# A change to a kernel

A Trainium2 kernel in raw Bass. Each change is traced through the code before it is run; then its result is given, and at the end why.

## The inputs

From the reference program:

~~~python
kernel_name = 'mk_conv_seq_d1_conv_nhwc128_r2_e515cf'
_drawn_inputs = setup_inputs
def setup_inputs(seed: int=0):
    np.random.seed(seed)
    _w = jnp.asarray
    def _rec_inputs():
        import jax
        import jax.numpy as jnp
        _gk = jax.random.key(seed)
        x = -0.0002928 + 1 * jax.random.normal(jax.random.fold_in(_gk, 1), (8, 32, 32, 64), jnp.float32)
        return x
    x = _rec_inputs()
    def _L0_conv_setup():
        import jax, jax.numpy as jnp
        import numpy as np
        GROUPS = 8
        EPS = 1e-05
        def group_norm(x, gamma, beta):
            B, H, W, C = x.shape
            g = GROUPS
            xg = x.reshape(B, H, W, g, C // g)
            mean = jnp.mean(xg, axis=(1, 2, 4), keepdims=True)
            var = jnp.var(xg, axis=(1, 2, 4), keepdims=True)
            xg = (xg - mean) / jnp.sqrt(var + EPS)
            return gamma * xg.reshape(B, H, W, C) + beta
        key = jax.random.key(seed)
        ks = jax.random.split(key, 6)
        B, H, W, C = (8, 32, 32, 64)
        s = 1.0 / np.sqrt(C)
        return {'x': jax.random.normal(ks[0], (B, H, W, C), jnp.float32), 'gamma': jnp.ones((C,), jnp.float32), 'beta': jnp.zeros((C,), jnp.float32), 'wq': jax.random.normal(ks[1], (C, C), jnp.float32) * s, 'bq': jnp.zeros((C,), jnp.float32), 'wk': jax.random.normal(ks[2], (C, C), jnp.float32) * s, 'bk': jnp.zeros((C,), jnp.float32), 'wv': jax.random.normal(ks[3], (C, C), jnp.float32) * s, 'bv': jnp.zeros((C,), jnp.float32), 'wp': jax.random.normal(ks[4], (C, C), jnp.float32) * s, 'bp': jnp.zeros((C,), jnp.float32)}
    _L0_conv_all = _L0_conv_setup()
    _L0_conv_in = {k: v for k, v in _L0_conv_all.items() if k in ('gamma', 'beta', 'wq', 'bq', 'wk', 'bk', 'wv', 'bv', 'wp', 'bp')}
    del _L0_conv_all
    return {'x': x, 'L0_conv_gamma': _L0_conv_in['gamma'], 'L0_conv_beta': _L0_conv_in['beta'], 'L0_conv_wq': _L0_conv_in['wq'], 'L0_conv_bq': _L0_conv_in['bq'], 'L0_conv_wk': _L0_conv_in['wk'], 'L0_conv_bk': _L0_conv_in['bk'], 'L0_conv_wv': _L0_conv_in['wv'], 'L0_conv_bv': _L0_conv_in['bv'], 'L0_conv_wp': _L0_conv_in['wp'], 'L0_conv_bp': _L0_conv_in['bp']}
def setup_inputs(seed=0):
    import zlib
    import numpy as np
    out = dict(_drawn_inputs(seed))
    spreads = {'L0_conv_gamma': (1.0, 0.2),
     'L0_conv_beta': (0.0, 0.1),
     'L0_conv_bq': (0.0, 0.562),
     'L0_conv_bk': (0.0, 0.8),
     'L0_conv_bv': (0.0, 0.1),
     'L0_conv_bp': (0.0, 0.1)}
    factors = {}
    for name, (base, spread) in spreads.items():
        noise = np.random.default_rng([zlib.crc32(name.encode()), seed]).standard_normal(out[name].shape)
        drawn = base * np.exp(spread * noise) if base else spread * noise
        out[name] = jnp.asarray(drawn.astype(out[name].dtype))
    for name, factor in factors.items():
        out[name] = (out[name] * factor).astype(out[name].dtype)
    return out
~~~

## The kernel

This version passes the check below. Parts that the changes do not touch are left out, as marked.

~~~python
import numpy as np
import concourse.bass as bass
from concourse import mybir
from contextlib import ExitStack
def attention_block(nc, packed_in, x_turned, inverse_rows, out, C):
    fp32 = mybir.dt.float32
    fp32r = mybir.dt.float32r
    ALU = mybir.AluOpType
    ACT = mybir.ActivationFunctionType
    AX = mybir.AxisListType
    BATCH, P, HALF = out.shape
    PIXELS = 2 * HALF
    T = PIXELS // P
    PAIRS = T // 2
    DEN_TILES = 4
    ROWS = P // DEN_TILES
    SQUARE = 32
    SCALE = float(C) ** -0.5
    EPS = 1e-5
    RING = 3
    SUMS = T - 1
    DMA = 16
    COLUMNS = 6
    CONSTS = 2 * P + COLUMNS
    def in_half_of_partitions(row):
        return row.rearrange("(o q) -> o q", o=1).to_broadcast([C, HALF])
    ctx = ExitStack()
    with ctx:
        def sb(name, shape, dt=fp32):
            return ctx.enter_context(nc.sbuf_tensor(name, shape, dt))
        def ps(name, shape):
            return ctx.enter_context(nc.psum_tensor(name, shape, fp32))
        def sem(name):
            return ctx.enter_context(nc.semaphore(name))
# ... lines 35 to 57 left out
        sum_T = sb("sum_T", [P, BATCH])
        minus_mean = sb("minus_mean", [P, BATCH])
        square_sum = sb("square_sum", [P, BATCH])
        var_eps = sb("var_eps", [P, BATCH])
# ... lines 62 to 85 left out
        scores = [ps(f"scores{u}", [P, PIXELS]) for u in range(2)]
        wide = ps("wide", [P, PIXELS])
        attn = ps("attn", [P, HALF])
        misc = ps("misc", [P, HALF])
        consts_loaded = sem("consts_loaded")
        weights_loaded = sem("weights_loaded")
# ... lines 92 to 107 left out
        biases_made = sem("biases_made")
        bias_q_done = sem("bias_q_done")
        key_shift_done = sem("key_shift_done")
        w_vp_made = sem("w_vp_made")
        w_vp_done = sem("w_vp_done")
        bias_out_made = sem("bias_out_made")
        bias_out_done = sem("bias_out_done")
        first_sum_done = sem("first_sum_done")
        sum_T_done = sem("sum_T_done")
        mean_made = sem("mean_made")
        first_mean_done = sem("first_mean_done")
        mean_done = sem("mean_done")
        squares_done = sem("squares_done")
        var_made = sem("var_made")
        var_eps_done = sem("var_eps_done")
        rstd_done = sem("rstd_done")
        first_gain_done = sem("first_gain_done")
# ... lines 125 to 167 left out
        def by_rows(ap):
            return ap.rearrange("p (t r c) -> p r t c", r=2, c=C)
        def turned_by_rows(buffer):
            return buffer.rearrange("p (r k) -> p r k", r=2)[:, :, 0:PAIRS * C].rearrange("p r (t c) -> p r t c", c=C)
        def exists(b):
            return b < BATCH
        def key_block(i):
            return PAIRS - 1 - i // 2
        def flip_of(b, i):
            return (i + 1) % 2 if b == 0 else i % 2
        FIRST_KEY = slice(0, P)
        STEPS = slice(P, HALF)
        MEAN_COL = slice(2 * P, 2 * P + 1)
        SECOND_MEAN_COL = slice(2 * P + 1, 2 * P + 2)
        VAR_COL = slice(2 * P + 2, 2 * P + 3)
        LAST = BATCH - 1
# ... lines 184 to 186 left out
            def load_turned(z):
                sp.dma_start(x_T[z][:, :], x_turned[z]).then_inc(xT_loaded[z], DMA)
            def place_max(p):
                sp.wait_ge(max_turned, DEN_TILES * p)
                if p <= 2:
                    sp.wait_ge(rows_cleared, 2)
                else:
                    sp.wait_ge(scores_made, T * (p - 1))
                for row in (0, C):
                    sp.dma_start(max_rows[p % 2][row:row + 1, :].bitcast(fp32).rearrange("o (t q) -> o t q", t=T),
                                 max_T[p % 2][0:T, :]).then_inc(max_placed[p % 2], DMA)
            def keep_inverse(b):
                sp.wait_ge(inv_turned, DEN_TILES * (b + 1))
                sp.dma_start(inverse_rows[b], inv_T[b % 2][0:T, :]).then_inc(inverse_kept, DMA)
            def spread_inverse(b):
                sp.wait_ge(inverse_kept, DMA * (b + 1))
                if b >= 2:
                    sp.wait_ge(y_mul_done, b - 1)
                for h in range(2):
                    sp.dma_start(inv_all[b % 2][h * C:(h + 1) * C, :],
                                 in_half_of_partitions(inverse_rows[b, h * PAIRS:(h + 1) * PAIRS].rearrange("t p -> (t p)"))
                                 ).then_inc(inverse_spread[b % 2], DMA)
            def store(b):
                sp.wait_ge(y_done, b + 1)
                sp.dma_start(out[b], y_out[b % 2][:, :]).then_inc(y_stored[b % 2], DMA)
# ... lines 212 to 236 left out
        def _(pool):
            def rstd_of(z):
                pool.wait_ge(var_eps_done, z + 1)
                nc.gpsimd.tensor_tensor(rstd[:, z:z + 1], var_eps[:, z:z + 1], minus_half[:, :],
                                        ALU.pow).then_inc(rstd_done, 1)
            def first_steps(s):
                if s == 0:
                    pool.wait_ge(first_xn_done, 1)
                else:
                    pool.wait_ge(xn_done, s)
                nc.gpsimd.tensor_tensor(keyed[s % 2][:, STEPS], xn[s][:, 0:HALF - P], xn[s][:, P:HALF],
                                        ALU.subtract).then_inc(first_steps_done, 1)
            def steps_of_input(z):
                pool.wait_ge(xT_loaded[z], DMA)
                nc.gpsimd.tensor_tensor(x_steps[z - 2][:, :], x_T[z][:, 0:HALF - P], x_T[z][:, P:HALF],
                                        ALU.subtract).then_inc(x_steps_done, 1)
            def split_keys(s):
                pool.wait_ge(key_hi_done, s + 1)
                if s >= RING:
                    pool.wait_ge(scores_made, T * (s - RING + 1))
                nc.gpsimd.tensor_tensor(key_lo[s % RING][:, :], keyed[s % 2][:, :],
                                        key_hi[s % RING][:, :].bitcast(fp32), ALU.subtract).then_inc(key_lo_done, 1)
            def sum_probs(b, i):
                pool.wait_ge(exp_done, T * b + i + 1)
                if i == 1:
                    if b >= 2:
                        pool.wait_ge(den_made, b - 1)
                    so_far = probs[0]
                else:
                    pool.wait_ge(sum_done, SUMS * b + i - 1)
                    so_far = prob_sum[b % 2]
                nc.gpsimd.tensor_tensor(prob_sum[b % 2][:, :], so_far[:, :], probs[i][:, :],
                                        ALU.add).then_inc(sum_done, 1)
# ... lines 270 to 316 left out
        def _(act):
            def sum_turned(z):
                act.wait_ge(xT_loaded[z], DMA)
                if z > 1:
                    act.wait_ge(sum_T_done, z - 1)
                nc.scalar.activation(unused[0][:, :], x_T[z][:, :], ACT.Copy,
                                     accum_out=sum_T[:, z:z + 1]).then_inc(sum_T_done, 1)
            def sum_squares(z):
                if z < 2:
                    act.wait_ge(first_mean_done, z + 1)
                else:
                    act.wait_ge(mean_done, max(z - 2, 1))
                if z > 0:
                    act.wait_ge(squares_done, z)
                nc.scalar.activation(unused[1][:, :], x_T[z][:, :], ACT.Square, bias=minus_mean[:, z:z + 1],
                                     accum_out=square_sum[:, z:z + 1]).then_inc(squares_done, 1)
            def gain_of(s):
                act.wait_ge(rstd_done, s + 1)
                nc.scalar.activation(gain_col[:, s:s + 1], rstd[:, s:s + 1], ACT.Identity,
                                     scale=gamma_col).then_inc(gain_done, 1)
            def round_q(s, x_half, made_in):
                half = slice(x_half * HALF, (x_half + 1) * HALF)
                if x_half == 0:
                    act.wait_ge(q_made, s + 1)
                nc.scalar.activation(q_hi[s % RING][:, half], made_in, ACT.Identity,
                                     bias=bias_q[:, 0:1]).then_inc(q_hi_done, 1)
            def shift_of_image(s):
                if s == 1:
                    act.wait_ge(first_mean_done, 2)
                else:
                    act.wait_ge(mean_done, max(s - 2, 1))
                act.wait_ge(gain_done, s)
                nc.scalar.activation(minus_mean_gain[:, s:s + 1], minus_mean[:, s:s + 1], ACT.Identity,
                                     scale=gain_col[:, s:s + 1]).then_inc(minus_mean_gain_done, 1)
            def normalise(s):
                if s == 1:
                    act.wait_ge(first_mean_done, 2)
                else:
                    act.wait_ge(mean_done, max(s - 2, 1))
                if s <= 2:
                    shift_of_image(s)
                act.wait_ge(minus_mean_gain_done, s)
                nc.scalar.activation(xn[s][:, :], x_T[s][:, :], ACT.Identity, bias=minus_mean_gain[:, s:s + 1],
                                     scale=gain_col[:, s:s + 1]).then_inc(xn_done, 1)
            def round_k(s):
                act.wait_ge(xn_done, s)
                if s >= 2:
                    act.wait_ge(chunk_made, T * (s - 1))
                nc.scalar.activation(k_hi[s % 2][:, :], xn[s][:, :], ACT.Identity,
                                     bias=key_shift[:, 0:1]).then_inc(k_hi_done, 1)
            def shift_first_key(s):
                if s == 0:
                    act.wait_ge(first_xn_done, 1)
                    act.wait_ge(key_shift_done, 1)
                else:
                    act.wait_ge(xn_done, s)
                if s >= 2:
                    act.wait_ge(key_lo_done, s - 1)
                nc.scalar.activation(keyed[s % 2][:, FIRST_KEY], xn[s][:, HALF - P:HALF], ACT.Identity,
                                     bias=key_shift[:, 0:1]).then_inc(first_key_done, 1)
            def scale_steps(s):
                if s < 4:
                    act.wait_ge(first_x_steps_done, s - 1)
                else:
                    act.wait_ge(x_steps_done, s - 3)
                act.wait_ge(key_lo_done, s - 1)
                nc.scalar.activation(keyed[s % 2][:, STEPS], x_steps[s - 2][:, :], ACT.Identity,
                                     scale=gain_col[:, s:s + 1]).then_inc(later_steps_done, 1)
            def round_keys(s):
                act.wait_ge(first_key_done, s + 1)
                if s < 2:
                    act.wait_ge(first_steps_done, s + 1)
                else:
                    act.wait_ge(later_steps_done, s - 1)
                if s >= RING:
                    act.wait_ge(scores_made, T * (s - RING + 1))
                nc.scalar.copy(key_hi[s % RING][:, :], keyed[s % 2][:, :]).then_inc(key_hi_done, 1)
            def copy_values(s, made_in):
                act.wait_ge(values_made, s + 1)
                nc.scalar.copy(values[s][:, :], made_in).then_inc(values_done, 1)
            def copy_values_by_rows(s, made_in):
                act.wait_ge(values_made, s + 1)
                nc.scalar.copy(by_rows(values[s][:, :]), turned_by_rows(made_in)).then_inc(values_done, 1)
            def exp_tile(b, i):
                act.wait_ge(scores_made, T * b + i + 1)
                if b > 0:
                    act.wait_ge(pv_done, T * (b - 1) + i + 1)
                    act.wait_ge(sum_done, SUMS * (b - 1) + max(i, 1))
                nc.scalar.activation(probs[i][:, :], scores[flip_of(b, i)][:, :], ACT.Exp,
                                     scale=SCALE).then_inc(exp_done, 1)
            def copy_attn(b):
                act.wait_ge(pv_done, T * b + T)
                if b >= 2:
                    act.wait_ge(outcome_staged, b - 1)
                nc.scalar.copy(attn_T[b % 2][:, :], attn[:, :]).then_inc(attn_copied, 1)
            def stage_outcome(b):
                act.wait_ge(attn_copied, b + 1)
                act.wait_ge(den_turned, b + 1)
                act.wait_ge(var_eps_done, min(b + 5, BATCH))
                act.wait_ge(mean_done, min(b + 2, BATCH - 3))
                nc.scalar.copy(misc[:, :], attn_T[b % 2][:, :]).then_inc(outcome_staged, 1)
            act.wait_ge(ones_done, 1)
            nc.scalar.activation(table_use[:, :], ones[:, 0:1], ACT.Exp)
            sum_squares(0)
            act.wait_ge(w_qk_made, 1)
            nc.scalar.copy(w_qk[:, :], wide[:, 0:P]).then_inc(w_qk_done, 1)
            sum_turned(1)
            act.wait_ge(w_vp_made, 1)
            act.wait_ge(zeros_done, 1)
            for rows in (slice(0, C), slice(C, P)):
                nc.scalar.copy(w_vp[rows, rows], scores[0][rows, 0:C]).then_inc(w_vp_done, 1)
            sum_squares(1)
            act.wait_ge(q_made, 1)
            act.wait_ge(bias_q_done, 1)
            nc.scalar.activation(q_hi[0][:, 0:P], scores[1][:, 0:P], ACT.Identity,
                                 bias=bias_q[:, 0:1]).then_inc(q_chunk_done, 1)
            nc.scalar.activation(q_hi[0][:, P:HALF], scores[1][:, P:HALF], ACT.Identity,
                                 bias=bias_q[:, 0:1]).then_inc(q_hi_done, 1)
            round_q(0, 1, scores[1][:, HALF:PIXELS])
            for x_half in range(2):
                half = slice(x_half * HALF, (x_half + 1) * HALF)
                act.wait_ge(q_hi_done, x_half + 1)
                nc.scalar.activation(q_first[:, half], scores[1][:, half], ACT.Identity,
                                     bias=bias_q[:, 0:1]).then_inc(q_first_done, 1)
            shift_first_key(0)
            round_keys(0)
            gain_of(1)
            normalise(1)
            copy_values(0, misc[:, :])
            round_k(1)
            shift_first_key(1)
            copy_values_by_rows(1, scores[1][:, :])
            sum_turned(2)
            act.wait_ge(consts_loaded, DMA)
            act.wait_ge(max_done, T)
            nc.scalar.activation(diag_max[:, HALF + 3 * P:PIXELS], identity, ACT.Identity,
                                 scale=chunk_max[:, 0, T - 1:T].bitcast(fp32)).then_inc(last_diag_done, 1)
            round_q(1, 0, attn[:, :])
            round_q(1, 1, misc[:, :])
            exp_tile(0, 0)
            exp_tile(0, 1)
            round_keys(1)
            sum_turned(3)
            exp_tile(0, 2)
            exp_tile(0, 3)
            sum_squares(2)
            exp_tile(0, 4)
            sum_squares(3)
            exp_tile(0, 5)
            gain_of(2)
            normalise(2)
            shift_first_key(2)
            exp_tile(0, 6)
            scale_steps(2)
            exp_tile(0, 7)
            round_keys(2)
            round_k(2)
            copy_values_by_rows(2, scores[0][:, :])
            round_q(2, 0, scores[1][:, 0:HALF])
            round_q(2, 1, scores[1][:, HALF:PIXELS])
            sum_turned(4)
            for b in range(1, LAST):
                s, z = b + 2, b + 3
                exp_tile(b, 0)
                exp_tile(b, 1)
                copy_attn(b - 1)
                exp_tile(b, 2)
                exp_tile(b, 3)
                if exists(s):
                    gain_of(s)
                exp_tile(b, 4)
                exp_tile(b, 5)
                if exists(s):
                    shift_of_image(s)
                exp_tile(b, 6)
                if exists(s):
                    normalise(s)
                exp_tile(b, 7)
                if exists(s):
                    shift_first_key(s)
                    scale_steps(s)
                if exists(z):
                    sum_squares(z)
                if exists(s):
                    round_k(s)
                    copy_values_by_rows(s, scores[0][:, :])
                    round_q(s, 0, scores[1][:, 0:HALF])
                    round_q(s, 1, scores[1][:, HALF:PIXELS])
                    round_keys(s)
# ... lines 506 to 516 left out
        def _(dve):
            def add_eps(z, minus_variance):
                dve.wait_ge(var_made, z + 1)
                nc.vector.tensor_scalar(var_eps[:, z:z + 1], minus_variance, -1.0, EPS, ALU.mult,
                                        ALU.add).then_inc(var_eps_done, 1)
            def copy_means(b):
                if b == 0:
                    dve.wait_ge(mean_made, 4)
                    first, count = 2, 2
                else:
                    dve.wait_ge(mean_made, b + 4)
                    first, count = b + 3, 1
                nc.vector.tensor_copy(minus_mean[:, first:first + count],
                                      misc[:, 2 * P:2 * P + count]).then_inc(mean_done, 1)
            def split_q(s, x_half, made_in):
                half = slice(x_half * HALF, (x_half + 1) * HALF)
                dve.wait_ge(q_hi_done, 2 * s + x_half + 1)
                nc.vector.scalar_tensor_tensor(q_lo[s % RING][:, half], made_in, bias_q[:, 0:1],
                                               q_hi[s % RING][:, half].bitcast(fp32), ALU.add,
                                               ALU.subtract).then_inc(q_lo_done, 1)
            def reduce_chunk(p, j, made_in):
                if not exists(p):
                    return
                dve.wait_ge(chunk_made, T * p + j + 1)
                nc.vector.reduce_max(chunk_max[:, p, j:j + 1], made_in[:, :], AX.X).then_inc(max_done, 1)
            def turn_max(p):
                dve.wait_ge(max_done, T * p + T)
                if p >= 3:
                    dve.wait_ge(max_placed[p % 2], 2 * DMA * ((p - 1) // 2))
                for g in range(DEN_TILES):
                    part = slice(g * SQUARE, (g + 1) * SQUARE)
                    nc.vector.transpose(max_T[p % 2][:, part], chunk_max[part, p, :].bitcast(fp32)).then_inc(max_turned, 1)
            def turn_denominators(b, made_in):
                dve.wait_ge(den_made, b + 1)
                nc.vector.transpose(den_T[b % 2][:, :], made_in[:, 0:PIXELS // DEN_TILES]).then_inc(den_turned, 1)
            def invert(b):
                dve.wait_ge(den_turned, b + 1)
                if b == 0:
                    dve.wait_ge(inv_den_cleared, 1)
                nc.vector.reciprocal(inv_den[:, b, 0:T], den_T[b % 2][:, 0:PIXELS // DEN_TILES:SQUARE]).then_inc(inv_done, 1)
            def turn_inverse(b, part_numbers):
                dve.wait_ge(inv_done, b + 1)
                if b >= 2:
                    dve.wait_ge(inverse_kept, DMA * (b - 1))
                for g in part_numbers:
                    part = slice(g * SQUARE, (g + 1) * SQUARE)
                    nc.vector.transpose(inv_T[b % 2][:, part], inv_den[part, b, :]).then_inc(inv_turned, 1)
            def divide(b):
                dve.wait_ge(outcome_staged, b + 1)
                dve.wait_ge(inverse_spread[b % 2], 2 * DMA * (b // 2 + 1))
                nc.vector.tensor_tensor(misc[:, :], misc[:, :], inv_all[b % 2][:, :], ALU.mult).then_inc(y_mul_done, 1)
            def finish(b):
                dve.wait_ge(y_mul_done, b + 1)
                if b == 0:
                    dve.wait_ge(bias_out_done, 1)
                if b >= 2:
                    dve.wait_ge(y_stored[b % 2], DMA * (b // 2))
                nc.vector.scalar_tensor_tensor(y_out[b % 2][:, :], misc[:, :], bias_out[:, 0:1], xn[b][:, :],
                                               ALU.add, ALU.add).then_inc(y_done, 1)
            def sum_last(b, i):
                dve.wait_ge(exp_done, T * b + i + 1)
                if i == 1:
                    dve.wait_ge(den_made, b - 1)
                    so_far = probs[0]
                else:
                    dve.wait_ge(last_sum_done, i - 1)
                    so_far = prob_sum[b % 2]
                nc.vector.tensor_tensor(prob_sum[b % 2][:, :], so_far[:, :], probs[i][:, :],
                                        ALU.add).then_inc(last_sum_done, 1)
            nc.vector.memset(ones[:, :], 1.0).then_inc(ones_done, 1)
            nc.vector.memset(minus_ones[:, :], -1.0).then_inc(minus_done, 1)
            nc.vector.memset(chunk_max[:, :, :].bitcast(fp32), 0.0).then_inc(chunk_max_cleared, 1)
            nc.vector.memset(inv_den[:, :, :], 0.0).then_inc(inv_den_cleared, 1)
            nc.vector.memset(w_vp[:, :], 0.0).then_inc(zeros_done, 1)
            dve.wait_ge(minus_done, 1)
            nc.vector.tensor_copy(guard[:, :], minus_ones[:, :]).then_inc(guard_done, 1)
            dve.wait_ge(xT_loaded[0], DMA)
            nc.vector.reduce_sum(sum_T[:, 0:1], x_T[0][:, :], AX.X).then_inc(first_sum_done, 1)
            dve.wait_ge(mean_made, 1)
            nc.vector.tensor_copy(minus_mean[:, 0:1], attn[:, 0:1]).then_inc(first_mean_done, 1)
            add_eps(0, attn[:, 1:2])
            dve.wait_ge(consts_loaded, DMA)
            dve.wait_ge(rstd_done, 1)
            nc.vector.tensor_tensor(gain_col[:, 0:1], rstd[:, 0:1], gamma_col, ALU.mult).then_inc(first_gain_done, 1)
            dve.wait_ge(first_mean_done, 1)
            dve.wait_ge(first_gain_done, 1)
            nc.vector.tensor_scalar(xn[0][:, :], x_T[0][:, :], minus_mean[:, 0:1], gain_col[:, 0:1],
                                    ALU.add, ALU.mult).then_inc(first_xn_done, 1)
            dve.wait_ge(mean_made, 2)
            dve.wait_ge(biases_made, 1)
            nc.vector.tensor_copy(bias_q[:, :], wide[:, HALF:HALF + 1]).then_inc(bias_q_done, 1)
            nc.vector.tensor_copy(key_shift[:, :], wide[:, HALF + 1:HALF + 2]).then_inc(key_shift_done, 1)
            nc.vector.tensor_copy(minus_mean[:, 1:2], wide[:, HALF + 2:HALF + 3]).then_inc(first_mean_done, 1)
            dve.wait_ge(key_shift_done, 1)
            dve.wait_ge(first_xn_done, 1)
            nc.vector.tensor_scalar(k_hi[0][:, :], xn[0][:, :], key_shift[:, 0:1], None,
                                    ALU.add).then_inc(k_first_hi_done, 1)
            for z in (2, 3):
                dve.wait_ge(xT_loaded[z], DMA)
                nc.vector.tensor_tensor(x_steps[z - 2][:, :], x_T[z][:, 0:HALF - P], x_T[z][:, P:HALF],
                                        ALU.subtract).then_inc(first_x_steps_done, 1)
            add_eps(1, wide[:, HALF + 3:HALF + 4])
            dve.wait_ge(chunk_max_cleared, 1)
            for j in range(T):
                reduce_chunk(0, j, wide if j % 2 else scores[0])
                if j == 1:
                    dve.wait_ge(bias_out_made, 1)
                    nc.vector.scalar_tensor_tensor(bias_out[:, :], attn[:, P:P + 1], beta_col, bp_col,
                                                   ALU.add, ALU.add).then_inc(bias_out_done, 1)
            split_q(1, 0, attn[:, :])
            reduce_chunk(1, 0, wide)
            split_q(1, 1, misc[:, :])
            for j in range(1, T):
                reduce_chunk(1, j, wide)
                if j == 2:
                    copy_means(0)
                if j == 4:
                    add_eps(2, misc[:, VAR_COL])
            turn_max(1)
            split_q(2, 0, scores[1][:, 0:HALF])
            split_q(2, 1, scores[1][:, HALF:PIXELS])
            add_eps(3, misc[:, VAR_COL])
            for b in range(1, LAST):
                p, s, z = b + 1, b + 2, b + 3
                reduce_chunk(p, 0, wide)
                reduce_chunk(p, 1, wide)
                if b >= 2:
                    divide(b - 2)
                    finish(b - 2)
                reduce_chunk(p, 2, wide)
                reduce_chunk(p, 3, wide)
                turn_denominators(b - 1, misc)
                reduce_chunk(p, 4, wide)
                invert(b - 1)
                turn_inverse(b - 1, (0,))
                reduce_chunk(p, 5, wide)
                turn_inverse(b - 1, (1, 2, 3))
                if exists(z):
                    copy_means(b)
                reduce_chunk(p, 6, wide)
                reduce_chunk(p, 7, wide)
                turn_max(p)
                if exists(s):
                    split_q(s, 0, scores[1][:, 0:HALF])
                    split_q(s, 1, scores[1][:, HALF:PIXELS])
                if exists(z):
                    add_eps(z, misc[:, VAR_COL])
            b = LAST
            divide(b - 2)
            finish(b - 2)
            sum_last(b, 1)
            sum_last(b, 2)
            turn_denominators(b - 1, misc)
            invert(b - 1)
            turn_inverse(b - 1, range(DEN_TILES))
            for i in range(3, T):
                sum_last(b, i)
            divide(b - 1)
            finish(b - 1)
            dve.wait_ge(den_made, BATCH)
            nc.vector.transpose(last_den_T[:, :], wide[:, 0:HALF]).then_inc(den_turned, 1)
            dve.wait_ge(den_turned, BATCH)
            nc.vector.reciprocal(last_inv[:, :], last_den_T[:, 0:HALF:SQUARE]).then_inc(last_inv_done, 1)
            dve.wait_ge(last_inv_done, 1)
            dve.wait_ge(y_mul_done, b - 1)
            nc.vector.transpose(inv_all[b % 2][:, :].rearrange("p (k i) -> p k i", i=SQUARE),
                                last_inv[:, :].unsqueeze(2).to_broadcast([P, HALF // SQUARE, SQUARE])
                                ).then_inc(last_inv_turned, 1)
            dve.wait_ge(last_inv_turned, 1)
            dve.wait_ge(pv_done, T * BATCH)
            dve.wait_ge(y_stored[b % 2], DMA * (b // 2))
            for h in range(2):
                half = slice(h * HALF // 2, (h + 1) * HALF // 2)
                nc.vector.tensor_tensor(y_out[b % 2][:, half], attn[:, half], inv_all[b % 2][:, half],
                                        ALU.mult).then_inc(last_mul_done, 1)
                dve.wait_ge(last_mul_done, h + 1)
# ... lines 693 to 695 left out
        def _(pe):
            def column_halves():
                return slice(0, C), slice(C, P)
            def group_mean(z, to):
                for cols in column_halves():
                    product = nc.tensor.matmul(to[cols, :], minus_mean_of_group[:, cols], sum_T[:, z:z + 1], start=True,
                                               stop=True)
                product.then_inc(mean_made, 1)
            def group_variance(z, to):
                for cols in column_halves():
                    product = nc.tensor.matmul(to[cols, :], minus_mean_of_group[:, cols], square_sum[:, z:z + 1], start=True,
                                               stop=True)
                product.then_inc(var_made, 1)
            def project_q(s, to):
                for x_half in range(2):
                    rows = slice(x_half * C, (x_half + 1) * C)
                    product = nc.tensor.matmul(to[x_half], w_qk[rows, :], xn[s][rows, :], start=True, stop=True)
                product.then_inc(q_made, 1)
            def project_values_by_rows(s, to):
                for tt in range(PAIRS):
                    for r in range(2):
                        rows = slice(r * C, (r + 1) * C)
                        product = nc.tensor.matmul(to[:, r * HALF + tt * C:r * HALF + (tt + 1) * C],
                                                   xn[s][rows, tt * P:(tt + 1) * P], w_vp[rows, rows], start=True, stop=True)
                product.then_inc(values_made, 1)
            def project_values(s, to):
                for tt in range(PAIRS):
                    block = slice(tt * P, (tt + 1) * P)
                    product = nc.tensor.matmul(to[:, block], xn[s][:, block], w_vp[:, :], start=True, stop=True)
                product.then_inc(values_made, 1)
            def max_chunk(p, j, to):
                chunk = slice(j * P, (j + 1) * P)
                for r in range(2):
                    rows, half = slice(r * C, (r + 1) * C), slice(r * HALF, (r + 1) * HALF)
                    product = nc.tensor.matmul(to[:, half], q_hi[p % RING][rows, chunk], k_hi[p % 2][rows, :],
                                               start=True, stop=True)
                product.then_inc(chunk_made, 1)
            def next_max_chunk(p, j):
                if not exists(p):
                    return
                if j == 0:
                    pe.wait_ge(q_hi_done, 2 * p + 2)
                    pe.wait_ge(k_hi_done, p)
                pe.wait_ge(max_done, T * p + j)
                max_chunk(p, j, wide)
            def score_terms(b, i, terms, final):
                tt, flip = i // 2, flip_of(b, i)
# ... lines 743 to 754 left out
            def subtract_first_max(i, h):
                half = slice(h * HALF, (h + 1) * HALF)
                product = nc.tensor.matmul(scores[flip_of(0, i)][:, half], guard[:, :], diag_max[:, half], start=False,
                                           stop=True, skip_group_check=True)
                if h == 1:
                    product.then_inc(scores_made, 1)
            def buffer_free(b, i):
                p = b + 1
                if i >= 2:
                    pe.wait_ge(exp_done, T * b + i - 1)
                elif b == 1:
                    pe.wait_ge(exp_done, T)
                else:
                    pe.wait_ge(exp_done, T * b + i - 1)
                if i == 0 and exists(p):
                    pe.wait_ge(values_done, p + 1)
                if i == 1 and exists(p):
                    pe.wait_ge(q_lo_done, 2 * p)
            def start_tile(b, i):
                if i == 0:
                    pe.wait_ge(key_lo_done, b + 1)
                    pe.wait_ge(q_lo_done, 2 * b)
                buffer_free(b, i)
                score_terms(b, i, (0, 1, 2), False)
            def subtract_max(b, i):
                if i == 0:
                    if b == 1:
                        pe.wait_ge(guard_done, 1)
                    pe.wait_ge(max_placed[b % 2], 2 * DMA * ((b + 1) // 2))
                score_terms(b, i, (3,), True)
            def next_tile(b, i):
                buffer_free(b, i)
                score_terms(b, i, (0, 1, 2), True)
            def weigh_values(b, i):
                flip = flip_of(b, i)
                pe.wait_ge(exp_done, T * b + i + 1)
                if i == 0:
                    pe.wait_ge(values_done, b + 1)
                    if b > 0:
                        pe.wait_ge(attn_copied, b)
                    else:
                        pe.wait_ge(q_lo_done, 1)
                for x_half in range(2):
                    t = 2 * key_block(i) + (x_half ^ flip)
                    product = nc.tensor.matmul(attn[x_half * C:(x_half + 1) * C, :], values[b][:, t * C:(t + 1) * C],
                                               probs[i][:, x_half * HALF:(x_half + 1) * HALF], start=(i == 0),
                                               stop=(i == T - 1), skip_group_check=True)
                product.then_inc(pv_done, 1)
            def denominators(b, term, to):
                queries = term[:, :].rearrange("p (t g q) -> p g t q", t=T, g=DEN_TILES)
                for g in range(DEN_TILES):
                    product = nc.tensor.matmul(to[g * ROWS:(g + 1) * ROWS, 0:PIXELS // DEN_TILES], ones[:, 0:ROWS],
                                               queries[:, g], start=True, stop=True)
                product.then_inc(den_made, 1)
            def last_denominators(b, to):
                for h in range(2):
                    product = nc.tensor.matmul(to[h * C:(h + 1) * C, 0:HALF], ones[:, 0:C],
                                               prob_sum[b % 2][:, h * HALF:(h + 1) * HALF], start=True, stop=True)
                product.then_inc(den_made, 1)
            def keep_warm(to, products):
                for _ in range(products):
                    nc.tensor.matmul(to[:, 0:P], ones[:, :], ones[:, :], start=True, stop=True)
            pe.wait_ge(ones_done, 1)
            keep_warm(scores[1], 8)
            pe.wait_ge(consts_loaded, DMA)
            pe.wait_ge(first_sum_done, 1)
            group_mean(0, attn[:, 0:1])
            keep_warm(scores[1], 5)
            pe.wait_ge(squares_done, 1)
            group_variance(0, attn[:, 1:2])
            pe.wait_ge(weights_loaded, DMA)
            nc.tensor.matmul(wide[:, 0:P], wq_turned, wk_turned, start=True, stop=True).then_inc(w_qk_made, 1)
            nc.tensor.matmul(wide[:, HALF + 1:HALF + 2], wk_turned, bk_col[0:C, :], start=True, stop=True)
            for rows in column_halves():
                product = nc.tensor.matmul(scores[0][rows, 0:C], w_v_turned, w_p, start=True, stop=True)
            product.then_inc(w_vp_made, 1)
            pe.wait_ge(w_qk_done, 1)
            nc.tensor.matmul(wide[:, HALF:HALF + 1], wk_turned, bq_col[0:C, :], start=True, stop=False)
            nc.tensor.matmul(wide[:, HALF:HALF + 1], w_qk[0:C, :], beta_col[0:C, :], start=False,
                             stop=True).then_inc(biases_made, 1)
            keep_warm(scores[1], 1)
            pe.wait_ge(sum_T_done, 1)
            group_mean(1, wide[:, HALF + 2:HALF + 3])
            keep_warm(scores[1], 2)
            pe.wait_ge(first_xn_done, 1)
            project_q(0, (scores[1][:, 0:HALF], scores[1][:, HALF:PIXELS]))
            pe.wait_ge(first_mean_done, 2)
            pe.wait_ge(squares_done, 2)
            group_variance(1, wide[:, HALF + 3:HALF + 4])
            pe.wait_ge(w_vp_done, 2)
            pe.wait_ge(q_chunk_done, 1)
            pe.wait_ge(k_first_hi_done, 1)
            max_chunk(0, 0, scores[0])
            pe.wait_ge(q_hi_done, 1)
            pe.wait_ge(var_eps_done, 2)
            max_chunk(0, 1, wide)
            for cols in column_halves():
                nc.tensor.matmul(attn[cols, P:P + 1], w_vp[0:C, 0:C], beta_col[0:C, :], start=True, stop=False)
                product = nc.tensor.matmul(attn[cols, P:P + 1], w_p, bv_col[0:C, :], start=False, stop=True)
            product.then_inc(bias_out_made, 1)
            pe.wait_ge(max_done, 1)
            max_chunk(0, 2, scores[0])
            project_values(0, misc)
            pe.wait_ge(max_done, 2)
            max_chunk(0, 3, wide)
            pe.wait_ge(q_first_done, 2)
            keep_warm(scores[1], 3)
            pe.wait_ge(q_hi_done, 2)
            pe.wait_ge(max_done, 3)
            max_chunk(0, 4, scores[0])
            keep_warm(scores[1], 3)
            pe.wait_ge(max_done, 4)
            max_chunk(0, 5, wide)
            pe.wait_ge(xn_done, 1)
            project_values_by_rows(1, scores[1])
            pe.wait_ge(bias_out_done, 1)
            keep_warm(attn, 2)
            pe.wait_ge(max_done, 5)
            max_chunk(0, 6, scores[0])
            pe.wait_ge(values_done, 2)
            pe.wait_ge(q_first_lo_done, 2)
            pe.wait_ge(key_lo_done, 1)
            score_terms(0, 0, (0, 1, 2), False)
            pe.wait_ge(max_done, 6)
            max_chunk(0, 7, wide)
            project_q(1, (attn[:, :], misc[:, :]))
            pe.wait_ge(guard_done, 1)
            pe.wait_ge(diag_done, PAIRS)
            subtract_first_max(0, 0)
            pe.wait_ge(max_done, 7)
            score_terms(0, 1, (0, 1, 2), False)
            subtract_first_max(1, 0)
            pe.wait_ge(diag_done, T - 1)
            pe.wait_ge(last_diag_done, 1)
            subtract_first_max(0, 1)
            next_max_chunk(1, 0)
            subtract_first_max(1, 1)
            next_max_chunk(1, 1)
            next_tile(0, 2)
            next_tile(0, 3)
            next_max_chunk(1, 2)
            weigh_values(0, 0)
            weigh_values(0, 1)
            pe.wait_ge(q_lo_done, 2)
            pe.wait_ge(sum_T_done, 3)
            group_mean(2, misc[:, MEAN_COL])
            group_mean(3, misc[:, SECOND_MEAN_COL])
            next_max_chunk(1, 3)
            next_tile(0, 4)
            next_tile(0, 5)
            next_max_chunk(1, 4)
            pe.wait_ge(mean_done, 1)
            pe.wait_ge(squares_done, 3)
            group_variance(2, misc[:, VAR_COL])
            weigh_values(0, 2)
            weigh_values(0, 3)
            next_max_chunk(1, 5)
            next_tile(0, 6)
            next_tile(0, 7)
            next_max_chunk(1, 6)
            weigh_values(0, 4)
            weigh_values(0, 5)
            next_max_chunk(1, 7)
            pe.wait_ge(xn_done, 2)
            pe.wait_ge(exp_done, T)
            project_values_by_rows(2, scores[0])
            project_q(2, (scores[1][:, 0:HALF], scores[1][:, HALF:PIXELS]))
            weigh_values(0, 6)
            pe.wait_ge(squares_done, 4)
            group_variance(3, misc[:, VAR_COL])
            for b in range(1, LAST):
                p, s, z = b + 1, b + 2, b + 3
                next_max_chunk(p, 0)
                start_tile(b, 0)
                start_tile(b, 1)
                subtract_max(b, 0)
                next_max_chunk(p, 1)
                subtract_max(b, 1)
                weigh_values(b - 1, T - 1)
                next_tile(b, 2)
                next_max_chunk(p, 2)
                next_tile(b, 3)
                if b >= 2:
                    pe.wait_ge(y_done, b - 1)
                pe.wait_ge(sum_done, SUMS * b)
                denominators(b - 1, prob_sum[(b - 1) % 2], misc)
                next_tile(b, 4)
                next_max_chunk(p, 3)
                next_tile(b, 5)
                weigh_values(b, 0)
                next_max_chunk(p, 4)
                next_tile(b, 6)
                next_tile(b, 7)
                next_max_chunk(p, 5)
                weigh_values(b, 1)
                weigh_values(b, 2)
                if exists(z):
                    pe.wait_ge(den_turned, b)
                    pe.wait_ge(sum_T_done, z)
                    group_mean(z, misc[:, MEAN_COL])
                next_max_chunk(p, 6)
                if exists(s):
                    pe.wait_ge(xn_done, s)
                    pe.wait_ge(exp_done, T * b + T - 1)
                    project_values_by_rows(s, scores[0])
                    pe.wait_ge(exp_done, T * b + T)
                    project_q(s, (scores[1][:, 0:HALF], scores[1][:, HALF:PIXELS]))
                    next_max_chunk(p, 7)
                    for i in range(3, T - 1):
                        weigh_values(b, i)
                if exists(z):
                    pe.wait_ge(squares_done, z + 1)
                    group_variance(z, misc[:, VAR_COL])
            b, p = LAST - 1, LAST
            weigh_values(b, 3)
            next_max_chunk(p, 7)
            start_tile(p, 0)
            start_tile(p, 1)
            for i in range(4, T - 1):
                weigh_values(b, i)
            subtract_max(p, 0)
            subtract_max(p, 1)
            weigh_values(b, T - 1)
            b = LAST
            next_tile(b, 2)
            next_tile(b, 3)
            weigh_values(b, 0)
            pe.wait_ge(y_done, b - 1)
            pe.wait_ge(sum_done, SUMS * b)
            denominators(b - 1, prob_sum[(b - 1) % 2], misc)
            next_tile(b, 4)
            next_tile(b, 5)
            weigh_values(b, 1)
            weigh_values(b, 2)
            next_tile(b, 6)
            next_tile(b, 7)
            for i in range(3, T - 1):
                weigh_values(b, i)
            pe.wait_ge(last_sum_done, SUMS)
            last_denominators(b, wide)
            weigh_values(b, T - 1)
def kernel(**inputs):
    import numpy as _np
# ... lines 998 to 1018 left out
    for name in ("packed", "x_turned"):
        arrays[f"in_{name}_dram"] = of[name]
        args.append(nc.dram_tensor(f"in_{name}_dram", of[name].shape, _mybir.dt.from_np(of[name].dtype),
                                   kind="ExternalInput").ap())
    shape = of["x_turned"].shape
    inverse_rows = nc.dram_tensor("inverse_rows", (images, pixels // (2 * channels), 2 * channels), _mybir.dt.float32,
                                  kind="Internal").ap()
    out = nc.dram_tensor("out_0_dram", shape, _mybir.dt.float32, kind="ExternalOutput").ap()
# ... lines 1027 to 1031 left out
~~~

## The check

Each version is built for the chip and then run in the instruction-level simulator with its race detector on. The run must end, and the outputs must be finite and agree with the reference within bounds. A version can fail by a data race, a semaphore race, a deadlock, NaN or inf, wrong values, a read of memory that it has not written, or a refusal by the build. The simulator fills memory that was never written with NaN and refuses most reads of bytes that still belong to an earlier tile.

## Change 1, to the kernel above

~~~diff
--- before.py
+++ after.py
@@ -425,7 +425,6 @@
             act.wait_ge(zeros_done, 1)
             for rows in (slice(0, C), slice(C, P)):
                 nc.scalar.copy(w_vp[rows, rows], scores[0][rows, 0:C]).then_inc(w_vp_done, 1)
-            sum_squares(1)
             act.wait_ge(q_made, 1)
             act.wait_ge(bias_q_done, 1)
             nc.scalar.activation(q_hi[0][:, 0:P], scores[1][:, 0:P], ACT.Identity,
@@ -433,6 +432,7 @@
             nc.scalar.activation(q_hi[0][:, P:HALF], scores[1][:, P:HALF], ACT.Identity,
                                  bias=bias_q[:, 0:1]).then_inc(q_hi_done, 1)
             round_q(0, 1, scores[1][:, HALF:PIXELS])
+            sum_squares(1)
             for x_half in range(2):
                 half = slice(x_half * HALF, (x_half + 1) * HALF)
                 act.wait_ge(q_hi_done, x_half + 1)
@@ -602,23 +602,24 @@
             dve.wait_ge(first_gain_done, 1)
             nc.vector.tensor_scalar(xn[0][:, :], x_T[0][:, :], minus_mean[:, 0:1], gain_col[:, 0:1],
                                     ALU.add, ALU.mult).then_inc(first_xn_done, 1)
-            dve.wait_ge(mean_made, 2)
             dve.wait_ge(biases_made, 1)
             nc.vector.tensor_copy(bias_q[:, :], wide[:, HALF:HALF + 1]).then_inc(bias_q_done, 1)
             nc.vector.tensor_copy(key_shift[:, :], wide[:, HALF + 1:HALF + 2]).then_inc(key_shift_done, 1)
-            nc.vector.tensor_copy(minus_mean[:, 1:2], wide[:, HALF + 2:HALF + 3]).then_inc(first_mean_done, 1)
             dve.wait_ge(key_shift_done, 1)
             dve.wait_ge(first_xn_done, 1)
             nc.vector.tensor_scalar(k_hi[0][:, :], xn[0][:, :], key_shift[:, 0:1], None,
                                     ALU.add).then_inc(k_first_hi_done, 1)
+            dve.wait_ge(mean_made, 2)
+            nc.vector.tensor_copy(minus_mean[:, 1:2], attn[:, 2:3]).then_inc(first_mean_done, 1)
             for z in (2, 3):
                 dve.wait_ge(xT_loaded[z], DMA)
                 nc.vector.tensor_tensor(x_steps[z - 2][:, :], x_T[z][:, 0:HALF - P], x_T[z][:, P:HALF],
                                         ALU.subtract).then_inc(first_x_steps_done, 1)
-            add_eps(1, wide[:, HALF + 3:HALF + 4])
             dve.wait_ge(chunk_max_cleared, 1)
             for j in range(T):
                 reduce_chunk(0, j, wide if j % 2 else scores[0])
+                if j == 0:
+                    add_eps(1, attn[:, 3:4])
                 if j == 1:
                     dve.wait_ge(bias_out_made, 1)
                     nc.vector.scalar_tensor_tensor(bias_out[:, :], attn[:, P:P + 1], beta_col, bp_col,
@@ -832,22 +833,24 @@
             nc.tensor.matmul(wide[:, HALF:HALF + 1], wk_turned, bq_col[0:C, :], start=True, stop=False)
             nc.tensor.matmul(wide[:, HALF:HALF + 1], w_qk[0:C, :], beta_col[0:C, :], start=False,
                              stop=True).then_inc(biases_made, 1)
-            keep_warm(scores[1], 1)
-            pe.wait_ge(sum_T_done, 1)
-            group_mean(1, wide[:, HALF + 2:HALF + 3])
             keep_warm(scores[1], 2)
             pe.wait_ge(first_xn_done, 1)
             project_q(0, (scores[1][:, 0:HALF], scores[1][:, HALF:PIXELS]))
-            pe.wait_ge(first_mean_done, 2)
-            pe.wait_ge(squares_done, 2)
-            group_variance(1, wide[:, HALF + 3:HALF + 4])
+            pe.wait_ge(sum_T_done, 1)
+            group_mean(1, attn[:, 2:3])
+            keep_warm(misc, 2)
             pe.wait_ge(w_vp_done, 2)
             pe.wait_ge(q_chunk_done, 1)
             pe.wait_ge(k_first_hi_done, 1)
             max_chunk(0, 0, scores[0])
             pe.wait_ge(q_hi_done, 1)
+            pe.wait_ge(bias_q_done, 1)
+            pe.wait_ge(key_shift_done, 1)
+            max_chunk(0, 1, wide)
+            pe.wait_ge(first_mean_done, 2)
+            pe.wait_ge(squares_done, 2)
+            group_variance(1, attn[:, 3:4])
             pe.wait_ge(var_eps_done, 2)
-            max_chunk(0, 1, wide)
             for cols in column_halves():
                 nc.tensor.matmul(attn[cols, P:P + 1], w_vp[0:C, 0:C], beta_col[0:C, :], start=True, stop=False)
                 product = nc.tensor.matmul(attn[cols, P:P + 1], w_p, bv_col[0:C, :], start=False, stop=True)
@@ -889,16 +892,16 @@
             subtract_first_max(0, 1)
             next_max_chunk(1, 0)
             subtract_first_max(1, 1)
+            next_tile(0, 2)
             next_max_chunk(1, 1)
-            next_tile(0, 2)
             next_tile(0, 3)
-            next_max_chunk(1, 2)
             weigh_values(0, 0)
-            weigh_values(0, 1)
             pe.wait_ge(q_lo_done, 2)
             pe.wait_ge(sum_T_done, 3)
             group_mean(2, misc[:, MEAN_COL])
             group_mean(3, misc[:, SECOND_MEAN_COL])
+            next_max_chunk(1, 2)
+            weigh_values(0, 1)
             next_max_chunk(1, 3)
             next_tile(0, 4)
             next_tile(0, 5)
~~~

### Trace

1. The hunks, in order.
 - ACT: `sum_squares(1)` moves from before the first `q_hi` writes to after `round_q(0, 1, ...)`. It touches x_T[1], minus_mean column 1, square_sum, unused[1], first_mean_done, squares_done.
 - DVE: the wait `mean_made >= 2` and the copy of minus_mean column 1 move after `k_hi[0]`; the copy's source changes from wide to `attn[:, 2:3]`.
 - DVE: `add_eps(1, ...)` moves into the j loop after `reduce_chunk(0, 0)`; it reads `attn[:, 3:4]`.
 - PE start: `keep_warm(scores[1], 1)` goes; `group_mean(1)` goes to attn column 2, after `project_q(0)`; `keep_warm(misc, 2)` is new. `max_chunk(0, 1, wide)` precedes `group_variance(1, attn[:, 3:4])` and gains waits on bias_q_done and key_shift_done.
 - PE later: `next_tile(0, 2)` precedes `next_max_chunk(1, 1)`; `weigh_values(0, 0)` and the means of images 2 and 3 precede `next_max_chunk(1, 2)` and `weigh_values(0, 1)`.

 Sizes: C = 64, P = 128, HALF = 512, PIXELS = 1024, T = 8, BATCH = 8. PSUM is 2+2 (scores), 2 (wide), 1 (attn), 1 (misc) = 8 banks; no tensor is added. Lines of the pool and SP programs, buffer declarations and part of `score_terms` are left out.

2. Does the moved `sum_squares(1)` close a cycle? ACT now needs `q_made >= 1` and `bias_q_done >= 1` first. PE reaches `project_q(0)` after `first_xn_done`. DVE makes bias_q after only `biases_made >= 1`, before its new wait on mean_made. So ACT gets through q_hi_done 2 and then waits for `first_mean_done >= 2`. That needs mean_made 2, from `group_mean(1, attn[:, 2:3])`, whose wait is `sum_T_done >= 1`; ACT ran `sum_turned(1)` much earlier. The chain is acyclic.

3. Could `group_mean(1)` write attn while DVE still reads it? DVE reads columns 0 and 1 in the copy of minus_mean column 0 and in `add_eps(0, attn[:, 1:2])`. PE has waited `first_xn_done >= 1`. The xn[0] instruction waits first_gain_done, whose instruction waits rstd_done 1, which waits var_eps_done 1, the increment of `add_eps(0)`. It also waits first_mean_done 1. Both reads are complete before the write.

4. DVE reads `attn[:, 2:3]` after mean_made 2, which sits on the second column half's matmul. By the Trainium skill's TensorE page matmuls complete in program order, so the first half has landed too. Until that read finishes PE writes misc, scores[0] and wide; its next attn write is `group_variance(1)`, behind `pe.wait_ge(first_mean_done, 2)`. No bank collision.

5. `group_variance(1)` reads square_sum column 1 behind `squares_done >= 2`. Its start flag clears bits in attn, but column 2 has already been copied, and the Trainium skill's PSUM page says that bits are cleared and data kept. `add_eps(1, attn[:, 3:4])` waits var_made 2. The next attn matmul, into `attn[cols, P:P + 1]`, stands behind `var_eps_done >= 2`. That closes the read against the write.

6. Is the new place of `add_eps(1)` a deadlock? DVE at j = 0 waits chunk_made 1, then var_made 2. PE between those two points needs q_hi_done 1, bias_q_done, key_shift_done, first_mean_done 2 and squares_done 2. DVE issued all of its share before the loop, including the x_steps, which need loads only, and ACT's share follows from step 2. PE's first wait on max_done comes after bias_out_made: `max_done >= 1`, given by the already issued `reduce_chunk(0, 0)`. After var_eps_done 2 PE makes bias_out, which DVE needs at j = 1. No cycle.

7. `max_chunk(0, 1, wide)` used to stand behind var_eps_done 2. What did that wait cover? It covered the DVE reads of wide columns 512 and 513. The two new waits name exactly those: bias_q_done and key_shift_done. The old third and fourth columns (514, 515) are no longer used. ACT's read of `wide[:, 0:P]` is covered by w_qk_done, already waited. q_hi[0] chunk 1 lies in columns 128 to 255, written by the activation that raises q_hi_done to 1; k_hi[0] by k_first_hi_done.

8. `max_chunk(0, 0, scores[0])` lost the earlier waits first_mean_done 2 and squares_done 2. Its operands: q_hi[0] chunk 0 by q_chunk_done, k_hi[0] by k_first_hi_done, and the w_vp reads of scores[0] by `w_vp_done >= 2`. Nothing depended on the lost pair.

9. `keep_warm(misc, 2)` writes misc[:, 0:128] from ones. The first reader of misc is `copy_values(0, misc)`, after values_made 1 from `project_values(0, misc)`, which rewrites all 512 columns with start=True. No other engine touches misc at that time. In scores[1] there is no PE write between `project_q(0)` and `q_first_done >= 2`.

10. Does the delay of var_eps_done 2 trouble the pool? rstd_of(1) waits for it; the pool's order is not printed. The PE and ACT steps before var_eps_done 2 use only rstd_done 1 from the pool, already consumed by xn[0], so the pool cannot be the missing link. The ACT consumer, `gain_of(1)`, comes after round_keys(0).

11. Second PE region. `next_tile(0, 2)`: buffer_free waits exp_done 1. flip_of(0, 2) = 1 and flip_of(0, 0) = 1, so scores[1] has been read. exp_tile(0, 0) needs scores_made 1, from `subtract_first_max(0, 1)` above. `next_max_chunk(1, 1)` waits max_done 9, the reduce of chunk (1, 0), whose chunk_made 9 is issued earlier. `next_tile(0, 3)` waits exp_done 2; scores_made 2 came from `subtract_first_max(1, 1)`. All of these are issued before they are needed.

12. `weigh_values(0, 0)` waits exp_done 1, values_done 1 and q_lo_done 1; the last follows ACT's and DVE's reads of attn. The interposed means go to misc and the chunk to wide, so attn's bits survive until `weigh_values(0, 1)` accumulates. The count of pv_done keeps its order.

13. Means 2 and 3: sum_T_done 3 needs `sum_turned(3)`, after exp_tile(0, 1) and round_keys(1) on ACT. Neither needs chunk (1, 2) nor pv_done. Does DVE hold q_lo_done 2 behind chunk (1, 2)? Its order is split_q(1, 0), reduce(1, 0), split_q(1, 1), then reduce(1, 1): no. misc is free after q_lo_done 2, which follows q_hi_done 4. `next_max_chunk(1, 2)` then waits max_done 10, from reduce(1, 1). DVE's copy_means(0) after reduce(1, 2) finds mean_made 4; `group_variance(2, misc)` still waits mean_done 1.

14. Semaphore order: chunk_made, mean_made, var_made, scores_made and first_mean_done each have one incrementing engine, and their counts stay in the order their waits assume. The moved instructions keep legal operands: fp32 PSUM columns, with one PSUM input per DVE instruction.

15. No fault was found. The riskiest new access is the attn bank shared between the statistics of images 0 and 1 and the bias products; it is closed by `pe.wait_ge(first_mean_done, 2)` and `pe.wait_ge(var_eps_done, 2)`, and at its start by first_xn_done. The move of the wide chunk is closed by the two added waits. The residual risk lies in left-out lines, such as aliasing of unused[1] or hidden pool order. The forecast is a pass.

Verdict before the run: it passes the check (chance of passing: 92 in 100).

### Result

The version passed the check.

## Why change 1 passed

A near version failed with a data race:

~~~text
PsumBankConflict: PSUM bank conflict (core 0): DVE READ(attn) and the earlier PE WRITE(attn) both use PSUM bank 6, partitions 0-31, and nothing orders them: the earlier instruction is PE instruction #39 and engine DVE is only synchronized with PE instructions through #37.
Prior Instruction I-1380 :  PE Matmult out=[dt.float32@attn_set+128:[[512, 64], [1, 1]]] in=[dt.float32@packed_set+260:[[646, 64], [1, 1]], dt.float32@packed_set+582:[[646, 64], [1, 64]]] start_tensor_calc=False stop_tensor_calc=True tile_size=(64, 64) tile_position=(0, 0) 
[cut]
~~~

From that version to this one:

~~~diff
--- before.py
+++ after.py
@@ -851,4 +851,5 @@
             pe.wait_ge(squares_done, 2)
             group_variance(1, attn[:, 3:4])
+            pe.wait_ge(var_eps_done, 2)
             for cols in column_halves():
                 nc.tensor.matmul(attn[cols, P:P + 1], w_vp[0:C, 0:C], beta_col[0:C, :], start=True, stop=False)
~~~

The change puts image 1's mean and variance into `attn[:, 2:3]` and `attn[:, 3:4]`, so PSUM bank 6 now carries statistics that DVE reads and, right after, the bias products PE writes at `attn[cols, P:P + 1]`. The columns differ, but the bank is one; by the Trainium skill's PSUM page two engines collide by bank and quadrant, not by address.

The risky pair is `add_eps(1, attn[:, 3:4])` on DVE against the matmuls into `attn[cols, P:P + 1]`. DVE's wait `var_made` orders the variance product before the read, and nothing about what PE issues next. `pe.wait_ge(var_eps_done, 2)`, placed between `group_variance(1, attn[:, 3:4])` and the bias matmuls, holds them until the read is complete.

The near version lacks only that line. Its message names a DVE read of attn against an earlier PE write of attn, bank 6, partitions 0-31, with DVE synchronised only through PE #37 and the write being #39. That write's output, `attn_set+128` with 64 partitions and one column, is column P of a bias product: counted in program order, PE's 36th and 37th matmuls are `group_variance(1)` and the 38th and 39th are the first two bias matmuls. DVE is synchronised through the 37th by its wait on `var_made`, so the read is that of `add_eps(1)`.

The mean's read of column 2 is covered earlier by `pe.wait_ge(first_mean_done, 2)`, which holds PE's next write of attn. In the kernel before the change `add_eps(1)` read wide, and the same wait stood before `max_chunk(0, 1, wide)`.

The trace in hindsight. The forecast was right. Step 5 decided it: it names the next attn matmul, the bias product, and the wait `var_eps_done >= 2` that stands before it, which is the line the near version lacks. Step 4 closes the mean's read and step 7 the displaced wait on wide. The doubt in step 15 about left-out lines (aliasing of `unused[1]`, the pool's order) is settled for the simulator by the pass; step 10 holds whatever the pool's unprinted order is, since what precedes `var_eps_done >= 2` takes only `rstd_done` 1 from the pool. A chip run is not run.

To carry over. When small results are moved into another PSUM bank, check that every read of them by DVE or ACT is waited for by PE before its next matmul into any column of that bank and quadrant, unless the read itself waits for that matmul too, since a wait that orders only the producing matmul before the read does not hold back the matmul after it.
